# Per-image combine matmuls moved from fp32 to split float32r operands, with setup weights and operand buffers sharing memory

A Trainium2 kernel in raw Bass, reviewed for correctness before it was run.

## The reference

~~~python
import numpy as np
import jax
import jax.numpy as jnp
def _softmax(x, axis=-1):
    return jax.nn.softmax(x, axis=axis)
def _gelu(x):
    return jax.nn.gelu(x, approximate=True)
def _silu(x):
    return jax.nn.silu(x)
def _sigmoid(x):
    return jax.nn.sigmoid(x)
def _layernorm(x, axis=-1, eps=1e-5):
    m = jnp.mean(x, axis=axis, keepdims=True)
    v = jnp.var(x, axis=axis, keepdims=True)
    return (x - m) / jnp.sqrt(v + eps)
def _scatter_add(tgt, idx, src, axis=0):
    return tgt.at[idx].add(src)
def _segment_sum(src, seg, n):
    return jax.ops.segment_sum(src, seg, n)
kernel_name = 'mk_conv_preact_d1_conv_nhwc256_90a124'
def setup_inputs(seed: int = 0):
    np.random.seed(seed)
    _w = jnp.asarray
    def _rec_inputs():
        import jax
        import jax.numpy as jnp
        _gk = jax.random.key(seed)
        x = -0.0003929 + 0.9999 * jax.random.normal(jax.random.fold_in(_gk, 1), (16, 64, 64, 256), jnp.float32)
        return x
    x = _rec_inputs()
    def _L0_conv_setup():
        import jax, jax.numpy as jnp
        import numpy as np
        B, H, W, C = (16, 64, 64, 256)
        key = jax.random.key(seed)
        k1, k2, k3 = jax.random.split(key, 3)
        x = jax.random.normal(k1, (B, H, W, C), dtype=jnp.float32)
        W_qkv = jax.random.normal(k2, (C, 3 * C), dtype=jnp.float32) / np.sqrt(C)
        W_out = jax.random.normal(k3, (C, C), dtype=jnp.float32) / np.sqrt(C)
        b_out = jnp.zeros((C,), dtype=jnp.float32)
        return {'x': x, 'W_qkv': W_qkv, 'W_out': W_out, 'b_out': b_out}
    _L0_conv_all = _L0_conv_setup()
    _L0_conv_in = {k: v for k, v in _L0_conv_all.items() if k in ('W_qkv', 'W_out', 'b_out', )}
    del _L0_conv_all
    return {
        "x": x,
        "L0_conv_W_qkv": _L0_conv_in["W_qkv"],
        "L0_conv_W_out": _L0_conv_in["W_out"],
        "L0_conv_b_out": _L0_conv_in["b_out"],
    }
def reference(x, L0_conv_W_qkv, L0_conv_W_out, L0_conv_b_out):
    import jax
    import jax.numpy as jnp
    def _L0_conv_ref(x, W_qkv, W_out, b_out):
        import jax, jax.numpy as jnp
        import numpy as np
        B, H, W, C = (16, 64, 64, 256)
        b, h, w, c = x.shape
        n = h * w
        qkv = jnp.einsum('bhwc,cd->bhwd', x, W_qkv)
        q, k, v = jnp.split(qkv, 3, axis=-1)
        q = q.reshape(b, n, c).transpose(0, 2, 1)
        k = k.reshape(b, n, c).transpose(0, 2, 1)
        v = v.reshape(b, n, c).transpose(0, 2, 1)
        k = jax.nn.softmax(k, axis=-1)
        context = jnp.einsum('bdn,ben->bde', k, v)
        out = jnp.einsum('bde,bdn->ben', context, q)
        out = out.reshape(b, c, h, w).transpose(0, 2, 3, 1)
        return jnp.einsum('bhwc,cd->bhwd', out, W_out) + b_out
    def _gn(v, G=32, eps=1e-5):
        B_, H_, W_, C_ = v.shape
        g = v.reshape(B_, H_, W_, G, C_ // G)
        m = jnp.mean(g, axis=(1, 2, 4), keepdims=True)
        s = jnp.var(g, axis=(1, 2, 4), keepdims=True)
        return ((g - m) / jnp.sqrt(s + eps)).reshape(v.shape)
    def _ln_c(v, eps=1e-6):
        m = jnp.mean(v, axis=-1, keepdims=True)
        s = jnp.var(v, axis=-1, keepdims=True)
        return (v - m) / jnp.sqrt(s + eps)
    def _ln_t(v, eps=1e-5):
        m = jnp.mean(v, axis=-1, keepdims=True)
        s = jnp.var(v, axis=-1, keepdims=True)
        return (v - m) / jnp.sqrt(s + eps)
    def _to_tokens(v):
        B_, H_, W_, C_ = v.shape
        return v.reshape(B_, H_ * W_, C_)
    def _from_tokens(t, like):
        return t.reshape(like.shape)
    x = x + _L0_conv_ref(_gn(x), L0_conv_W_qkv, L0_conv_W_out, L0_conv_b_out)
    return x
_drawn_inputs = setup_inputs
def setup_inputs(seed=0):
    import zlib
    import numpy as np
    out = dict(_drawn_inputs(seed))
    spreads = {'L0_conv_b_out': (0.0, 0.1)}
    factors = {}
    for name, (base, spread) in spreads.items():
        noise = np.random.default_rng([zlib.crc32(name.encode()), seed]).standard_normal(out[name].shape)
        drawn = base * np.exp(spread * noise) if base else spread * noise
        out[name] = jnp.asarray(drawn.astype(out[name].dtype))
    for name, factor in factors.items():
        out[name] = (out[name] * factor).astype(out[name].dtype)
    return out
~~~

## The kernel before

This version passed the check below.

Parts that the change does not touch are left out, as marked.

~~~python
from contextlib import ExitStack
import concourse.bass as bass
from concourse import mybir
ALU = mybir.AluOpType
ACT = mybir.ActivationFunctionType
AX_X = mybir.AxisListType.X
F32 = mybir.dt.float32
F32R = mybir.dt.float32r
P = 128
GROUPS = 32
EPS = 1e-5
TILES = 4
CH = TILES * P
LATE = (6, 7)
TURN_ORDER = (4, 5, 6, 7, 0, 3, 1, 2)
DOUBLED = (3, 4, 5, 6, 7)
def build(nc: bass.Bass, x: bass.AP, w_qkv: bass.AP, w_out: bass.AP, b_out: bass.AP, out: bass.AP):
    B, H, W, C = x.shape
    NCH = H * W // CH
    CB = C // P
    GC = C // GROUPS
    assert CB == 2 and NCH == 8 and P % GC == 0
    x_chunks = x.rearrange("b h w c -> (b h w) c").rearrange("(g p t) c -> g p (t c)", p=P, t=TILES)
    out_chunks = out.rearrange("b h w c -> (b h w) c").rearrange("(g p t) c -> g p (t c)", p=P, t=TILES)
    with ExitStack() as ctx:
        def sb(name, shape, dt=F32):
            return ctx.enter_context(nc.sbuf_tensor(name, shape, dt))
        def psum(name, shape):
            return ctx.enter_context(nc.psum_tensor(name, shape, F32))
        def sem(name):
            return ctx.enter_context(nc.semaphore(name))
        x_nat = sb("x_nat", [P, NCH, TILES * C])
        xt_hi = sb("xt_hi", [P, NCH + len(DOUBLED), CB, CH], F32R)
        with nc.sbuf_tensor("x0t", [P, NCH, CB, CH], F32) as x0t:
            pass
        xt_lo = sb("xt_lo", [P, NCH + len(DOUBLED), CB, CH], F32R)
        x_hi = sb("x_hi", [P, 2, TILES * C], F32R)
        x_lo = sb("x_lo", [P, 2, TILES * C], F32R)
        e_dn = sb("e_dn", [P, 2, CB, CH])
        e_hi = sb("e_hi", [P, 2, 2 * C], F32R)
        e_lo = sb("e_lo", [P, 2, 2 * C], F32R)
        o_stage = sb("o_stage", [P, 2, TILES * C])
        w_stage = e_dn[:].rearrange("p a d n -> p (a d n)")
        wqkv = w_stage[:, 0:CB * 3 * C].rearrange("p (j n) -> p j n", j=CB)
        wo = w_stage[:, CB * 3 * C:CB * 4 * C].rearrange("p (j n) -> p j n", j=CB)
        wk = sb("wk", [P, CB, C])
        wq_t = sb("wq_t", [P, CB, C])
        wvo = sb("wvo", [P, CB, C])
        wq_sum = sb("wq_sum", [P, C])
        b_row = sb("b_row", [1, C])
        b_tile = sb("b_tile", [P, C])
        ones = sb("ones", [P, P])
        zero_eye = sb("zero_eye", [P, 3 * P])
        ident = zero_eye[:, P:2 * P]
        eye = [zero_eye[:, P:3 * P], zero_eye[:, 0:2 * P]]
        grp = sb("grp", [P, P])
        neg_half = sb("neg_half", [P, CB])
        bn = sb("bn", [P, CB, NCH, 6])
        mv = sb("mv", [P, CB, 2])
        wait_holder = sb("wait_holder", [P, 1])
        dev = sb("dev", [P, CB])
        var2 = sb("var2", [P, CB])
        neg_mean = sb("neg_mean", [P, CB])
        var_eps = sb("var_eps", [P, CB])
        rstd = sb("rstd", [P, CB])
        neg_mean_bc = sb("neg_mean_bc", [P, CB, P])
        wk_hi = sb("wk_hi", [P, CB, C], F32R)
        wk_lo = sb("wk_lo", [P, CB, C], F32R)
        wvo_r = sb("wvo_r", [P, CB, C])
        cmax = sb("cmax", [P, NCH, CB])
        neg_max = sb("neg_max", [P, NCH, CB])
        max_step = sb("max_step", [P, NCH, CB])
        alpha = sb("alpha", [P, NCH, CB])
        e_sum = sb("e_sum", [P, NCH, CB])
        z = sb("z", [P, CB])
        z_old = sb("z_old", [P, NCH, CB])
        rz = sb("rz", [P, CB])
        alpha_rz = sb("alpha_rz", [P, CB])
        acc = sb("acc", [P, CB, C])
        u_sb = sb("u_sb", [P, CB, C])
        m_full = acc
        m_hi = sb("m_hi", [P, CB, C], F32R)
        m_lo = sb("m_lo", [P, CB, C], F32R)
        m_diff = u_sb
        wv_t = u_sb
        bias = sb("bias", [P, C])
        ps_k = psum("ps_k", [P, 2, CB, CH])
        ps_t = psum("ps_t", [P, 2, 2 * C])
        ps_a = psum("ps_a", [P, 2, CB * C])
        def ps_keys(j):
            return ps_k[:, (j + 1) % 2, :, :]
        def ps_result(p):
            return ps_k[:, (p if p < 5 else p + 1) % 2, :, :]
        def ps_turn_0(p):
            return (ps_a, ps_t)[p % 2]
        def ps_turn(n):
            if n == 0:
                return ps_keys(NCH - 1)
            return (ps_t, ps_t, ps_a, ps_t, ps_a, ps_t, ps_a)[n - 1]
        w_loaded = sem("w_loaded")
        x_loaded = [sem(f"x_loaded{p}") for p in range(NCH)]
# ... lines 102 to 106 left out
        setup_ps = sem("setup_ps")
        setup_sb = sem("setup_sb")
        x0t_ps = sem("x0t_ps")
        x0t_full = sem("x0t_full")
        xt_ps_ready = sem("xt_ps_ready")
        xt_hi_ready = sem("xt_hi_ready")
        xt_lo_ready = sem("xt_lo_ready")
        mv_ready = sem("mv_ready")
        mean_ps = sem("mean_ps")
        mean_read = sem("mean_read")
        var2_ready = sem("var2_ready")
        var_ps = sem("var_ps")
        var_eps_ready = sem("var_eps_ready")
        rstd_ready = sem("rstd_ready")
        wk_hi_ready = sem("wk_hi_ready")
        wk_ready = sem("wk_ready")
        scaled_ready = sem("scaled_ready")
        k0_ready = sem("k0_ready")
        k_ready = sem("k_ready")
        cmax_ready = sem("cmax_ready")
        shift_ready = sem("shift_ready")
        step_ready = sem("step_ready")
        alpha_ready = sem("alpha_ready")
        e_ready = sem("e_ready")
        et_ready = sem("et_ready")
        e_hi_ready = sem("e_hi_ready")
        e_lo_ready = sem("e_lo_ready")
        x_hi_ready = sem("x_hi_ready")
        x_lo_ready = sem("x_lo_ready")
        a_ready = sem("a_ready")
        a_added = sem("a_added")
        z_old_ready = sem("z_old_ready")
        z_ready = sem("z_ready")
        rz_ready = sem("rz_ready")
        alpha_rz_ready = sem("alpha_rz_ready")
        a_scaled = sem("a_scaled")
        a_norm = sem("a_norm")
        u_ps = sem("u_ps")
        u_ready = sem("u_ready")
        m_ps = sem("m_ps")
        m_full_ready = sem("m_full_ready")
        m_hi_ready = sem("m_hi_ready")
        m_ready = sem("m_ready")
        m_diff_ready = sem("m_diff_ready")
        bias_ps = sem("bias_ps")
        bias_ready = sem("bias_ready")
        r5_half_read = sem("r5_half_read")
        r_ready = sem("r_ready")
        o_ready = sem("o_ready")
        halves = ((0, 0), (0, 1), (1, 0))
        def slot(p, parity):
            return NCH + DOUBLED.index(p) if parity and p in DOUBLED else p
        def image_pairs(engine, period):
            with engine.Fori(0, (B - 2) // 2) as i:
# ... lines 161 to 164 left out
        def _(sp):
# ... lines 166 to 180 left out
            def period(b, parity, first=False, last=False):
# ... lines 182 to 190 left out
                for p in range(3):
                    store(b, p)
            period(0, 0, first=True)
            image_pairs(sp, period)
            period(B - 1, 1, last=True)
# ... lines 196 to 200 left out
        def _(pool):
# ... lines 202 to 215 left out
            def rstd_of(b):
                pool.wait_ge(var_eps_ready, b + 1)
                nc.gpsimd.tensor_tensor(rstd[:], var_eps[:], neg_half[:], ALU.pow).then_inc(rstd_ready, 1)
            def add_bias(b, p):
                pool.wait_ge(r_read, b * NCH + (p + 1))
# ... lines 221 to 223 left out
                nc.gpsimd.tensor_tensor(o, o, bias[:].unsqueeze(1).broadcast_to([P, TILES, C]),
                                        ALU.add).then_inc(o_ready, 1)
            def take_diff(b):
                pool.wait_ge(m_full_ready, b + 1)
# ... lines 228 to 244 left out
            for p in range(2, NCH):
                pool.wait_ge(xt_hi_ready, p + 1)
                nc.gpsimd.tensor_tensor(xt_lo[:, p, :, :], x0t[:, p, :, :], xt_hi[:, p, :, :].bitcast(F32),
                                        ALU.subtract).then_inc(xt_lo_ready, 1)
            period(0, 0, first=True)
            image_pairs(pool, period)
            period(B - 1, 1, last=True)
        @block.tensor
        def _(pe):
            def transposes(to, p):
                for c in range(CB):
                    for t in range(TILES):
# ... lines 257 to 274 left out
            def stats_mean(b):
                pe.wait_ge(mv_ready, b + 1)
                nc.tensor.matmul(ps_t[:, 0, 0:CB], grp[:], mv[:, :, 0], start=True, stop=True).then_inc(mean_ps, 1)
            def stats_var(b):
                pe.wait_ge(var2_ready, b + 1)
                nc.tensor.matmul(ps_t[:, 1, 0:CB], grp[:], var2[:], start=True, stop=True).then_inc(var_ps, 1)
            def keys_part(parity, j, d, n, c):
                ws, xs = halves[n]
# ... lines 283 to 315 left out
            def turn_e(b, j, h):
                for d in range(CB):
                    if h == 0:
                        pe.wait_ge(e_ready, b * (CB * NCH) + (CB * j + d + 1))
                    for u in range(2):
                        t = 2 * h + u
                        last = nc.tensor.transpose(ps_t[:, h, u * C + d * P:u * C + (d + 1) * P],
                                                   e_dn[:, j % 2, d, t * P:(t + 1) * P], ident)
                last.then_inc(et_ready, 1)
            def gather(b, j, h):
# ... lines 326 to 330 left out
                for u in range(2):
                    t = 2 * h + u
                    for d in range(CB):
                        for n, (es, xs) in enumerate(halves):
                            first = h == 0 and u == 0 and d == 0 and n == 0
                            final = h == 1 and u == 1 and n == 2
                            last = nc.tensor.matmul(ps_a[:, j % 2, d * C:(d + 1) * C],
                                                    (e_hi, e_lo)[es][:, h, u * C + d * P:u * C + (d + 1) * P],
                                                    (x_hi, x_lo)[xs][:, j % 2, t * C:(t + 1) * C],
                                                    start=first, stop=final, skip_group_check=True)
                if h == 1:
                    last.then_inc(a_ready, 1)
            def attend(b, parity, first, last):
# ... lines 344 to 355 left out
                if not first:
                    pe.wait_ge(r5_half_read, b)
                    keys(b, parity, 1, after_5=True)
                if not first:
                    pe.wait_ge(xt_lo_ready, b * NCH + NCH)
                gather(b, 0, 0)
                for j in range(1, NCH - 1):
                    if first:
                        pe.wait_ge(xt_lo_ready, j + 2)
                    keys(b, parity, j + 1)
                    pe.wait_ge(e_lo_ready, b * (2 * NCH) + (2 * j - 1))
                    turn_e(b, j, 0)
                    gather(b, j - 1, 1)
                    turn_e(b, j, 1)
                    gather(b, j, 0)
            def combine_u(b):
                for c in range(CB):
                    for d in range(CB):
                        if c == 0:
                            pe.wait_ge(a_norm, b * CB + (d + 1))
                        last = nc.tensor.matmul(ps_a[:, c, 0:C], acc[:, d, c * P:(c + 1) * P],
                                                wq_t[:, d, :], start=(d == 0), stop=(d == CB - 1))
                    last.then_inc(u_ps, 1)
            def combine_m(b):
                pe.wait_ge(scaled_ready, b + 1)
                pe.wait_ge(u_ready, b + 1)
                for i in range(CB):
                    for c in range(CB):
                        last = nc.tensor.matmul(ps_a[:, i, 0:C], u_sb[:, c, i * P:(i + 1) * P],
                                                wvo_r[:, c, :], start=(c == 0), stop=(c == CB - 1))
                    last.then_inc(m_ps, 1)
            def bias_row(b):
                pe.wait_ge(m_diff_ready, b + 1)
                for c in range(CB):
                    last = nc.tensor.matmul(ps_k[:, 1, 0, 0:C], neg_mean_bc[:, c, :], m_diff[:, c, :],
                                            start=(c == 0), stop=(c == CB - 1))
                last.then_inc(bias_ps, 1)
            def emit(b, parity, p, t0=0, t1=TILES, first=False, last_image=False):
                read = o_ready if last_image else r_read
                if p == 5:
                    pe.wait_ge(read, b * NCH + 5)
                elif p in (2, 3, 4) and t0 == 0:
                    pe.wait_ge(read, b * NCH + (p - 1))
                elif p == 0 and not first:
                    pe.wait_ge(r_read, b * NCH)
                if p == 0:
                    pe.wait_ge(m_hi_ready, b + 1)
                if p == 1 and t0 == 0:
                    pe.wait_ge(bias_ready, b + 1)
                for t in range(t0, t1):
                    n = 0
                    for ms, xs in halves:
                        if p == 0 and t == 0 and ms == 1:
                            pe.wait_ge(m_ready, b + 1)
                        for c in range(CB):
                            last = nc.tensor.matmul(ps_result(p)[:, t // 2, (t % 2) * C:(t % 2 + 1) * C],
                                                    (xt_hi, xt_lo)[xs][:, slot(p, parity), c, t * P:(t + 1) * P],
                                                    (m_hi, m_lo)[ms][:, c, :],
                                                    start=(t % 2 == 0 and n == 0), stop=(n == 3 * CB - 1),
                                                    skip_group_check=True)
                            n += 1
                if t1 == TILES:
# ... lines 418 to 422 left out
            for i, first_col in enumerate((0, 2 * C)):
                for n in range(CB):
                    for c in range(CB):
                        last = nc.tensor.transpose(
                            ps_k[:, i, n, c * P:(c + 1) * P],
                            wqkv[:, c, first_col + n * P:first_col + (n + 1) * P], ident)
                last.then_inc(setup_ps, 1)
            for p in range(2, NCH):
                turn_0(p)
            pe.wait_ge(setup_sb, 3)
            for c in range(CB):
                for e in range(CB):
                    last = nc.tensor.matmul(ps_k[:, 0, c, 0:C], wv_t[:, e, c * P:(c + 1) * P], wo[:, e, :],
                                            start=(e == 0), stop=(e == CB - 1))
            last.then_inc(setup_ps, 1)
            for d in range(CB):
                nc.tensor.matmul(ps_k[:, 1, 0, 0:C], ones[:], wq_t[:, d, :], start=(d == 0), stop=(d == CB - 1))
            nc.tensor.matmul(ps_k[:, 1, 1, 0:C], ones[0:1, :], b_row[:], start=True, stop=True).then_inc(setup_ps, 1)
            stats_mean(0)
            stats_var(0)
            pe.wait_ge(setup_sb, 6)
            def period(b, parity, first=False, last=False):
                def next_turn(n):
                    if not last:
                        turn(b + 1, n)
                def late(p, half):
                    if not first:
                        emit(b - 1, 1 - parity, p, 2 * half, 2 * half + 2)
                def early(p, t0=0, t1=TILES):
                    emit(b, parity, p, t0, t1, first, last)
                attend(b, parity, first, last)
                late(6, 0)
                gather(b, NCH - 2, 1)
                turn_e(b, NCH - 1, 0)
                turn_e(b, NCH - 1, 1)
                next_turn(0)
                late(6, 1)
                gather(b, NCH - 1, 0)
                gather(b, NCH - 1, 1)
                next_turn(1)
                if not last:
                    pe.wait_ge(xt_lo_ready, b * NCH + (NCH + 1))
                late(7, 0)
                combine_u(b)
                late(7, 1)
                combine_m(b)
                next_turn(2)
                next_turn(3)
                early(0)
                bias_row(b)
                next_turn(4)
                early(1, 0, 2)
                next_turn(5)
                early(1, 2, 4)
                next_turn(6)
                early(2)
# ... lines 479 to 486 left out
                early(4, 1, 4)
            period(0, 0, first=True)
            image_pairs(pe, period)
            period(B - 1, 1, last=True)
            emit(B - 1, 1, 5, last_image=True)
            emit(B - 1, 1, 6)
            pe.wait_ge(o_ready, B * NCH - 2)
            emit(B - 1, 1, 7)
        @block.scalar
        def _(act):
            def full_0(p):
                act.wait_ge(x0t_ps, p + 1)
                nc.scalar.activation(x0t[:, p, :, :], ps_turn_0(p)[:], ACT.Copy).then_inc(x0t_full, 1)
            def high_0(p):
                act.wait_ge(x0t_full, p + 1)
                nc.scalar.activation(xt_hi[:, p, :, :], x0t[:, p, :, :],
                                     ACT.Copy).then_inc(xt_hi_ready, 1)
            def turn(b, parity, n):
                if n == NCH - 1:
                    act.wait_ge(bn_ready, b + 1)
                else:
                    act.wait_ge(xt_ps_ready, (b - 1) * NCH + (n + 1))
                nc.scalar.activation(xt_hi[:, slot(TURN_ORDER[n], parity), :, :], ps_turn(n)[:],
                                     ACT.Copy).then_inc(xt_hi_ready, 1)
            def e_high(b, j, h):
                act.wait_ge(et_ready, b * (2 * NCH) + (2 * j + h + 1))
                nc.scalar.activation(e_hi[:, h, :], ps_t[:, h, :], ACT.Copy).then_inc(e_hi_ready, 1)
            def x_high(b, j):
                if j >= 2:
                    act.wait_ge(a_ready, b * NCH + (j - 1))
                nc.scalar.activation(x_hi[:, j % 2, :], x_nat[:, j, :], ACT.Copy).then_inc(x_hi_ready, 1)
            def exps(b, j):
                act.wait_ge(shift_ready, b * NCH + (j + 1))
                for d in range(CB):
                    last = nc.scalar.activation(e_dn[:, j % 2, d, :], ps_keys(j)[:, d, :], ACT.Exp,
                                                bias=neg_max[:, j, d:d + 1], accum_out=e_sum[:, j, d:d + 1])
                    last.then_inc(e_ready, 1)
                if j >= 1:
                    act.wait_ge(step_ready, b * (NCH - 1) + j)
                    nc.scalar.activation(alpha[:, j, :], max_step[:, j, :], ACT.Exp).then_inc(alpha_ready, 1)
            def attend(b, parity, first, last):
                for p in range(NCH):
                    act.wait_ge(x_loaded[p], b * 16 + 16)
                for j in range(NCH):
                    if j >= 1:
# ... lines 532 to 539 left out
            def emit(b, p, first=False):
                act.wait_ge(r_ready, b * NCH + (p + 1))
                if not (first and p < 2):
                    act.wait_ge(stored[p % 2], b * (16 * NCH // 2) + 16 * (p // 2))
                if p == 5:
                    o = o_stage[:, 1, :].rearrange("p (g n) -> p g n", g=2)
                    nc.scalar.activation(o[:, 0, :], ps_result(5)[:, 0, :], ACT.Copy).then_inc(r5_half_read, 1)
                    nc.scalar.activation(o[:, 1, :], ps_result(5)[:, 1, :], ACT.Copy).then_inc(r_read, 1)
                    return
                nc.scalar.activation(o_stage[:, p % 2, :], ps_result(p).rearrange("p g n -> p (g n)"),
                                     ACT.Copy).then_inc(r_read, 1)
            def period(b, parity, first=False, last=False):
                def next_turn(n):
# ... lines 553 to 574 left out
            for p in range(2):
                full_0(p)
                high_0(p)
            for i, to in enumerate((wq_t, wv_t)):
                act.wait_ge(setup_ps, i + 1)
                nc.scalar.activation(to[:], ps_k[:, i, :, 0:C], ACT.Copy).then_inc(setup_sb, 1)
            nc.scalar.activation(wk[:], wqkv[:, :, C:2 * C], ACT.Copy).then_inc(setup_sb, 1)
            for p in range(2, NCH):
                full_0(p)
            high_0(2)
            act.wait_ge(setup_ps, 3)
            nc.scalar.activation(wvo[:], ps_k[:, 0, :, 0:C], ACT.Copy).then_inc(setup_sb, 1)
            act.wait_ge(setup_ps, 4)
            nc.scalar.activation(wq_sum[:], ps_k[:, 1, 0, 0:C], ACT.Copy).then_inc(setup_sb, 1)
            nc.scalar.activation(b_tile[:], ps_k[:, 1, 1, 0:C], ACT.Copy).then_inc(setup_sb, 1)
            for p in range(3, NCH):
                high_0(p)
            act.wait_ge(setup_sb, 6)
            period(0, 0, first=True)
            image_pairs(act, period)
            period(B - 1, 1, last=True)
        @block.vector
        def _(dve):
            def stats_0(p):
                dve.wait_ge(x0t_full, p + 1)
                for c in range(CB):
                    last = nc.vector.bn_stats(bn[:, c, p, :], x0t[:, p, c, :])
                if p == NCH - 1:
                    last.then_inc(bn_ready, 1)
            def low_0(p):
# ... lines 605 to 607 left out
                nc.vector.tensor_tensor(xt_lo[:, p, :, :], x0t[:, p, :, :],
                                        xt_hi[:, p, :, :].bitcast(F32), ALU.subtract).then_inc(xt_lo_ready, 1)
            def turn_stats(b, n):
                if n == NCH - 1:
# ... lines 612 to 618 left out
            def turn_low(b, parity, n):
                s = slot(TURN_ORDER[n], parity)
                nc.vector.tensor_tensor(xt_lo[:, s, :, :], ps_turn(n)[:], xt_hi[:, s, :, :].bitcast(F32),
                                        ALU.subtract).then_inc(xt_lo_ready, 1)
            def turn(b, parity, n):
                turn_stats(b, n)
                turn_low(b, parity, n)
            def stats(b, parity, first=False):
# ... lines 627 to 635 left out
                dve.wait_ge(mean_ps, b + 1)
                nc.vector.tensor_tensor(dev[:], mv[:, :, 0], ps_t[:, 0, 0:CB], ALU.subtract)
                nc.vector.tensor_scalar(neg_mean[:], ps_t[:, 0, 0:CB], -1.0, None, ALU.mult).then_inc(mean_read, 1)
                dve.wait_ge(mean_read, b + 1)
                for c in range(CB):
                    last = nc.vector.scalar_tensor_tensor(out=var2[:, c:c + 1], in0=dev[:, c:c + 1],
                                                          scalar=dev[:, c:c + 1], in1=mv[:, c, 1:2],
                                                          op0=ALU.mult, op1=ALU.add)
                last.then_inc(var2_ready, 1)
                if first:
                    low_0(0)
                dve.wait_ge(var_ps, b + 1)
                nc.vector.tensor_scalar(var_eps[:], ps_t[:, 1, 0:CB], EPS, None,
                                        ALU.add).then_inc(var_eps_ready, 1)
                dve.wait_ge(rstd_ready, b + 1)
                for c in range(CB):
                    nc.vector.tensor_scalar(wk_hi[:, c, :], wk[:, c, :], rstd[:, c:c + 1], None,
                                            ALU.mult).then_inc(wk_hi_ready, 1)
                dve.wait_ge(wk_hi_ready, b * CB + CB)
                for c in range(CB):
                    last = nc.vector.scalar_tensor_tensor(out=wk_lo[:, c, :], in0=wk[:, c, :],
                                                          scalar=rstd[:, c:c + 1], in1=wk_hi[:, c, :].bitcast(F32),
                                                          op0=ALU.mult, op1=ALU.subtract)
                last.then_inc(wk_ready, 1)
                if first:
                    low_0(1)
                else:
                    dve.wait_ge(xt_hi_ready, b * NCH + NCH)
                    turn_low(b, parity, NCH - 1)
            def scale(b):
                for c in range(CB):
                    nc.vector.tensor_scalar(wvo_r[:, c, :], wvo[:, c, :], rstd[:, c:c + 1], None, ALU.mult)
                    last = nc.vector.tensor_scalar(neg_mean_bc[:, c, :], ones[:], neg_mean[:, c:c + 1], None,
                                                   ALU.mult)
                last.then_inc(scaled_ready, 1)
            def chunk_max(b, j):
                if j == 0:
                    dve.wait_ge(k0_ready, b + 1)
                    nc.vector.tensor_reduce(cmax[:, 0, 0:1], ps_keys(0)[:, 0, :], AX_X, ALU.max)
                    dve.wait_ge(k_ready, b * NCH + 1)
                    nc.vector.tensor_reduce(cmax[:, 0, 1:2], ps_keys(0)[:, 1, :], AX_X, ALU.max).then_inc(
                        cmax_ready, 1)
                    return
                dve.wait_ge(k_ready, b * NCH + (j + 1))
                nc.vector.tensor_reduce(cmax[:, j, :], ps_keys(j), AX_X, ALU.max).then_inc(cmax_ready, 1)
            def shift(b, j):
                dve.wait_ge(cmax_ready, b * NCH + (j + 1))
                if j == 0:
                    nc.vector.tensor_scalar(neg_max[:, 0, :], cmax[:, 0, :], -1.0, None,
                                            ALU.mult).then_inc(shift_ready, 1)
                    return
                nc.vector.scalar_tensor_tensor(out=neg_max[:, j, :], in0=cmax[:, j, :], scalar=-1.0,
                                               in1=neg_max[:, j - 1, :], op0=ALU.mult,
                                               op1=ALU.min).then_inc(shift_ready, 1)
                dve.wait_ge(shift_ready, b * NCH + (j + 1))
                nc.vector.tensor_tensor(max_step[:, j, :], neg_max[:, j, :], neg_max[:, j - 1, :],
                                        ALU.subtract).then_inc(step_ready, 1)
            def e_low(b, j, h):
                dve.wait_ge(e_hi_ready, b * (2 * NCH) + (2 * j + h + 1))
                nc.vector.tensor_tensor(e_lo[:, h, :], ps_t[:, h, :], e_hi[:, h, :].bitcast(F32),
                                        ALU.subtract).then_inc(e_lo_ready, 1)
            def add_z(b, j):
                if j == 0:
# ... lines 699 to 702 left out
                dve.wait_ge(z_ready, b * NCH + j)
                nc.vector.tensor_tensor(z_old[:, j, :], z[:], alpha[:, j, :], ALU.mult).then_inc(z_old_ready, 1)
                dve.wait_ge(z_old_ready, b * (NCH - 1) + j)
                nc.vector.tensor_tensor(z[:], z_old[:, j, :], e_sum[:, j, :], ALU.add).then_inc(z_ready, 1)
            def add_a(b, j):
                add_z(b, j)
                dve.wait_ge(a_ready, b * NCH + (j + 1))
                if j == 0:
                    nc.vector.tensor_copy(acc[:], ps_a[:, 0, :].rearrange("p (d c) -> p d c", d=CB)).then_inc(
                        a_added, 1)
                    return
                dve.wait_ge(a_added, b * (NCH - 1) + j)
                for d in range(CB):
                    last = nc.vector.scalar_tensor_tensor(out=acc[:, d, :], in0=acc[:, d, :],
                                                          scalar=alpha[:, j, d:d + 1],
                                                          in1=ps_a[:, j % 2, d * C:(d + 1) * C],
                                                          op0=ALU.mult, op1=ALU.add)
                last.then_inc(a_added, 1)
            def scale_a(b):
                add_z(b, NCH - 1)
                dve.wait_ge(z_ready, b * NCH + NCH)
                nc.vector.reciprocal(rz[:], z[:]).then_inc(rz_ready, 1)
                dve.wait_ge(rz_ready, b + 1)
                nc.vector.tensor_tensor(alpha_rz[:], alpha[:, NCH - 1, :], rz[:],
                                        ALU.mult).then_inc(alpha_rz_ready, 1)
                dve.wait_ge(alpha_rz_ready, b + 1)
                dve.wait_ge(a_added, b * (NCH - 1) + (NCH - 1))
                for d in range(CB):
                    last = nc.vector.tensor_scalar(acc[:, d, :], acc[:, d, :], alpha_rz[:, d:d + 1], None, ALU.mult)
                last.then_inc(a_scaled, 1)
            def finish_a(b):
                dve.wait_ge(a_scaled, b + 1)
                dve.wait_ge(a_ready, b * NCH + NCH)
                for d in range(CB):
                    nc.vector.scalar_tensor_tensor(out=acc[:, d, :], in0=ps_a[:, (NCH - 1) % 2, d * C:(d + 1) * C],
                                                   scalar=rz[:, d:d + 1], in1=acc[:, d, :],
                                                   op0=ALU.mult, op1=ALU.add).then_inc(a_norm, 1)
            def x_low(b, j):
                dve.wait_ge(x_hi_ready, b * NCH + (j + 1))
                nc.vector.tensor_tensor(x_lo[:, j % 2, :], x_nat[:, j, :], x_hi[:, j % 2, :].bitcast(F32),
                                        ALU.subtract).then_inc(x_lo_ready, 1)
            def attend(b, parity, first, last):
                for j in range(NCH):
                    if j == 1:
                        e_low(b, 0, 0)
                        e_low(b, 0, 1)
                    chunk_max(b, j)
                    if j >= 2:
                        e_low(b, j - 1, 0)
# ... lines 752 to 764 left out
                e_low(b, NCH - 1, 1)
                scale_a(b)
                if not last:
                    turn(b + 1, 1 - parity, 0)
                finish_a(b)
            def take_u(b):
                for c in range(CB):
                    dve.wait_ge(u_ps, b * CB + (c + 1))
                    last = nc.vector.scalar_tensor_tensor(out=u_sb[:, c, :], in0=wq_sum[:],
                                                          scalar=neg_mean[:, c:c + 1],
                                                          in1=ps_a[:, c, 0:C],
                                                          op0=ALU.mult, op1=ALU.add)
                last.then_inc(u_ready, 1)
            def take_m(b):
                for i in range(CB):
                    dve.wait_ge(m_ps, b * CB + (i + 1))
                    last = nc.vector.scalar_tensor_tensor(out=m_full[:, i, :], in0=ps_a[:, i, 0:C],
                                                          scalar=rstd[:, i:i + 1], in1=eye[i],
                                                          op0=ALU.mult, op1=ALU.add)
                last.then_inc(m_full_ready, 1)
                dve.wait_ge(m_full_ready, b + 1)
                nc.vector.tensor_copy(m_hi[:], m_full[:]).then_inc(m_hi_ready, 1)
                dve.wait_ge(m_hi_ready, b + 1)
                nc.vector.tensor_tensor(m_lo[:], m_full[:], m_hi[:].bitcast(F32), ALU.subtract).then_inc(m_ready, 1)
            def bias_row(b, first):
                dve.wait_ge(bias_ps, b + 1)
                if not first:
                    dve.wait_ge(o_ready, b * NCH)
                nc.vector.tensor_tensor(bias[:], ps_k[:, 1, 0, 0:C], b_tile[:], ALU.add).then_inc(bias_ready, 1)
            def emit(b, p):
                dve.wait_ge(r_ready, b * NCH + (p + 1))
                if p == 0:
                    dve.wait_ge(bias_ready, b + 1)
                dve.wait_ge(stored[p % 2], b * (16 * NCH // 2) + 16 * (p // 2))
                nc.vector.tensor_tensor(o_stage[:, p % 2, :].rearrange("p (g t c) -> p g t c", g=2, c=C),
                                        ps_result(p).rearrange("p g (t c) -> p g t c", c=C),
                                        bias[:].unsqueeze(1).unsqueeze(1).broadcast_to([P, 2, TILES // 2, C]),
                                        ALU.add).then_inc(o_ready, 1)
            for p in range(NCH - 1):
                stats_0(p)
            dve.wait_ge(setup_sb, 6)
            stats(0, 0, first=True)
            def period(b, parity, first=False, last=False):
                attend(b, parity, first, last)
                if not last:
                    turn_stats(b + 1, 1)
                take_u(b)
                if not last:
                    turn_low(b + 1, 1 - parity, 1)
                take_m(b)
                if not last:
                    turn(b + 1, 1 - parity, 2)
                    turn_stats(b + 1, 3)
                bias_row(b, first)
                if not last:
# ... lines 820 to 822 left out
                    stats(b + 1, 1 - parity)
            period(0, 0, first=True)
            image_pairs(dve, period)
            period(B - 1, 1, last=True)
            for p in range(NCH):
                emit(B - 1, p)
_INS = ["x", "L0_conv_W_qkv", "L0_conv_W_out", "L0_conv_b_out"]
def kernel(**inputs):
# ... lines 831 to 835 left out
    for name in _INS:
        a = np.ascontiguousarray(inputs[name])
        arrays[f"in_{name}_dram"] = a
        args.append(nc.dram_tensor(f"in_{name}_dram", a.shape, mybir.dt.from_np(a.dtype), kind="ExternalInput").ap())
    o = nc.dram_tensor("out_0_dram", inputs["x"].shape, F32, kind="ExternalOutput").ap()
# ... lines 841 to 844 left out
~~~

## The change

The two small per-image products, context times Wq and that result times Wv·Wout, ran as fp32 matmuls. They now run as three float32r products each (hi·hi, hi·lo, lo·hi) accumulated in PSUM. The weight halves are split once in setup, and the activation halves are split per image into `e_hi` and `e_lo`, which are idle at that point. The rstd scaling moves from the weights to `u`, so `wvo_r` disappears, and the fp32 weights borrow `acc` and `u_sb` during setup to save SBUF.

~~~diff
--- before.py
+++ after.py
@@ -43,10 +43,12 @@
         w_stage = e_dn[:].rearrange("p a d n -> p (a d n)")
         wqkv = w_stage[:, 0:CB * 3 * C].rearrange("p (j n) -> p j n", j=CB)
         wo = w_stage[:, CB * 3 * C:CB * 4 * C].rearrange("p (j n) -> p j n", j=CB)
         wk = sb("wk", [P, CB, C])
-        wq_t = sb("wq_t", [P, CB, C])
-        wvo = sb("wvo", [P, CB, C])
+        wq_hi = sb("wq_hi", [P, CB, C], F32R)
+        wq_lo = sb("wq_lo", [P, CB, C], F32R)
+        wvo_hi = sb("wvo_hi", [P, CB, C], F32R)
+        wvo_lo = sb("wvo_lo", [P, CB, C], F32R)
         wq_sum = sb("wq_sum", [P, C])
         b_row = sb("b_row", [1, C])
         b_tile = sb("b_tile", [P, C])
         ones = sb("ones", [P, P])
@@ -65,9 +67,8 @@
         rstd = sb("rstd", [P, CB])
         neg_mean_bc = sb("neg_mean_bc", [P, CB, P])
         wk_hi = sb("wk_hi", [P, CB, C], F32R)
         wk_lo = sb("wk_lo", [P, CB, C], F32R)
-        wvo_r = sb("wvo_r", [P, CB, C])
         cmax = sb("cmax", [P, NCH, CB])
         neg_max = sb("neg_max", [P, NCH, CB])
         max_step = sb("max_step", [P, NCH, CB])
         alpha = sb("alpha", [P, NCH, CB])
@@ -77,13 +78,17 @@
         rz = sb("rz", [P, CB])
         alpha_rz = sb("alpha_rz", [P, CB])
         acc = sb("acc", [P, CB, C])
         u_sb = sb("u_sb", [P, CB, C])
+        acc_hi, u_hi = (e_hi[:, i, :].rearrange("p (j n) -> p j n", j=CB) for i in range(2))
+        acc_lo, u_lo = (e_lo[:, i, :].rearrange("p (j n) -> p j n", j=CB) for i in range(2))
         m_full = acc
         m_hi = sb("m_hi", [P, CB, C], F32R)
         m_lo = sb("m_lo", [P, CB, C], F32R)
         m_diff = u_sb
+        wq_t = acc
         wv_t = u_sb
+        wvo = u_sb
         bias = sb("bias", [P, C])
         ps_k = psum("ps_k", [P, 2, CB, CH])
         ps_t = psum("ps_t", [P, 2, 2 * C])
         ps_a = psum("ps_a", [P, 2, CB * C])
@@ -120,8 +125,9 @@
         rstd_ready = sem("rstd_ready")
         wk_hi_ready = sem("wk_hi_ready")
         wk_ready = sem("wk_ready")
         scaled_ready = sem("scaled_ready")
+        w_low_ready = sem("w_low_ready")
         k0_ready = sem("k0_ready")
         k_ready = sem("k_ready")
         cmax_ready = sem("cmax_ready")
         shift_ready = sem("shift_ready")
@@ -140,9 +146,13 @@
         rz_ready = sem("rz_ready")
         alpha_rz_ready = sem("alpha_rz_ready")
         a_scaled = sem("a_scaled")
         a_norm = sem("a_norm")
+        acc_hi_ready = sem("acc_hi_ready")
+        acc_lo_ready = sem("acc_lo_ready")
         u_ps = sem("u_ps")
+        u_full_ready = sem("u_full_ready")
+        u_hi_ready = sem("u_hi_ready")
         u_ready = sem("u_ready")
         m_ps = sem("m_ps")
         m_full_ready = sem("m_full_ready")
         m_hi_ready = sem("m_hi_ready")
@@ -367,26 +377,29 @@
                     turn_e(b, j, 0)
                     gather(b, j - 1, 1)
                     turn_e(b, j, 1)
                     gather(b, j, 0)
+            def combine(to, left, right, low_ready, target, done):
+                for ws in (0, 1):
+                    if ws == 1:
+                        pe.wait_ge(low_ready, target)
+                    for i in range(CB):
+                        for xs in ((0, 1), (0,))[ws]:
+                            for j in range(CB):
+                                last = nc.tensor.matmul(to[:, i, 0:C], left[ws][:, j, i * P:(i + 1) * P],
+                                                        right[xs][:, j, :], start=(ws == 0 and xs == 0 and j == 0),
+                                                        stop=(ws == 1 and j == CB - 1), skip_group_check=True)
+                        if ws == 1:
+                            last.then_inc(done, 1)
             def combine_u(b):
-                for c in range(CB):
-                    for d in range(CB):
-                        if c == 0:
-                            pe.wait_ge(a_norm, b * CB + (d + 1))
-                        last = nc.tensor.matmul(ps_a[:, c, 0:C], acc[:, d, c * P:(c + 1) * P],
-                                                wq_t[:, d, :], start=(d == 0), stop=(d == CB - 1))
-                    last.then_inc(u_ps, 1)
+                pe.wait_ge(acc_hi_ready, b + 1)
+                combine(ps_a, (acc_hi, acc_lo), (wq_hi, wq_lo), acc_lo_ready, b + 1, u_ps)
             def combine_m(b):
-                pe.wait_ge(scaled_ready, b + 1)
-                pe.wait_ge(u_ready, b + 1)
-                for i in range(CB):
-                    for c in range(CB):
-                        last = nc.tensor.matmul(ps_a[:, i, 0:C], u_sb[:, c, i * P:(i + 1) * P],
-                                                wvo_r[:, c, :], start=(c == 0), stop=(c == CB - 1))
-                    last.then_inc(m_ps, 1)
+                pe.wait_ge(u_hi_ready, b + 1)
+                combine(ps_a, (u_hi, u_lo), (wvo_hi, wvo_lo), u_ready, b + 1, m_ps)
             def bias_row(b):
                 pe.wait_ge(m_diff_ready, b + 1)
+                pe.wait_ge(scaled_ready, b + 1)
                 for c in range(CB):
                     last = nc.tensor.matmul(ps_k[:, 1, 0, 0:C], neg_mean_bc[:, c, :], m_diff[:, c, :],
                                             start=(c == 0), stop=(c == CB - 1))
                 last.then_inc(bias_ps, 1)
@@ -439,9 +452,9 @@
                 nc.tensor.matmul(ps_k[:, 1, 0, 0:C], ones[:], wq_t[:, d, :], start=(d == 0), stop=(d == CB - 1))
             nc.tensor.matmul(ps_k[:, 1, 1, 0:C], ones[0:1, :], b_row[:], start=True, stop=True).then_inc(setup_ps, 1)
             stats_mean(0)
             stats_var(0)
-            pe.wait_ge(setup_sb, 6)
+            pe.wait_ge(setup_sb, 8)
             def period(b, parity, first=False, last=False):
                 def next_turn(n):
                     if not last:
                         turn(b + 1, n)
@@ -462,8 +475,10 @@
                 next_turn(1)
                 if not last:
                     pe.wait_ge(xt_lo_ready, b * NCH + (NCH + 1))
                 late(7, 0)
+                if first:
+                    pe.wait_ge(w_low_ready, 2)
                 combine_u(b)
                 late(7, 1)
                 combine_m(b)
                 next_turn(2)
@@ -583,14 +598,17 @@
                 full_0(p)
             high_0(2)
             act.wait_ge(setup_ps, 3)
             nc.scalar.activation(wvo[:], ps_k[:, 0, :, 0:C], ACT.Copy).then_inc(setup_sb, 1)
+            nc.scalar.activation(wvo_hi[:], ps_k[:, 0, :, 0:C], ACT.Copy).then_inc(setup_sb, 1)
+            act.wait_ge(setup_sb, 3)
+            nc.scalar.activation(wq_hi[:], wq_t[:], ACT.Copy).then_inc(setup_sb, 1)
             act.wait_ge(setup_ps, 4)
             nc.scalar.activation(wq_sum[:], ps_k[:, 1, 0, 0:C], ACT.Copy).then_inc(setup_sb, 1)
             nc.scalar.activation(b_tile[:], ps_k[:, 1, 1, 0:C], ACT.Copy).then_inc(setup_sb, 1)
             for p in range(3, NCH):
                 high_0(p)
-            act.wait_ge(setup_sb, 6)
+            act.wait_ge(setup_sb, 8)
             period(0, 0, first=True)
             image_pairs(act, period)
             period(B - 1, 1, last=True)
         @block.vector
@@ -663,9 +681,8 @@
                     dve.wait_ge(xt_hi_ready, b * NCH + NCH)
                     turn_low(b, parity, NCH - 1)
             def scale(b):
                 for c in range(CB):
-                    nc.vector.tensor_scalar(wvo_r[:, c, :], wvo[:, c, :], rstd[:, c:c + 1], None, ALU.mult)
                     last = nc.vector.tensor_scalar(neg_mean_bc[:, c, :], ones[:], neg_mean[:, c:c + 1], None,
                                                    ALU.mult)
                 last.then_inc(scaled_ready, 1)
             def chunk_max(b, j):
@@ -733,11 +750,17 @@
             def finish_a(b):
                 dve.wait_ge(a_scaled, b + 1)
                 dve.wait_ge(a_ready, b * NCH + NCH)
                 for d in range(CB):
-                    nc.vector.scalar_tensor_tensor(out=acc[:, d, :], in0=ps_a[:, (NCH - 1) % 2, d * C:(d + 1) * C],
-                                                   scalar=rz[:, d:d + 1], in1=acc[:, d, :],
-                                                   op0=ALU.mult, op1=ALU.add).then_inc(a_norm, 1)
+                    last = nc.vector.scalar_tensor_tensor(out=acc[:, d, :],
+                                                          in0=ps_a[:, (NCH - 1) % 2, d * C:(d + 1) * C],
+                                                          scalar=rz[:, d:d + 1], in1=acc[:, d, :],
+                                                          op0=ALU.mult, op1=ALU.add)
+                last.then_inc(a_norm, 1)
+                dve.wait_ge(a_norm, b + 1)
+                nc.vector.tensor_copy(acc_hi, acc[:]).then_inc(acc_hi_ready, 1)
+                dve.wait_ge(acc_hi_ready, b + 1)
+                nc.vector.tensor_tensor(acc_lo, acc[:], acc_hi.bitcast(F32), ALU.subtract).then_inc(acc_lo_ready, 1)
             def x_low(b, j):
                 dve.wait_ge(x_hi_ready, b * NCH + (j + 1))
                 nc.vector.tensor_tensor(x_lo[:, j % 2, :], x_nat[:, j, :], x_hi[:, j % 2, :].bitcast(F32),
                                         ALU.subtract).then_inc(x_lo_ready, 1)
@@ -773,8 +796,18 @@
                     last = nc.vector.scalar_tensor_tensor(out=u_sb[:, c, :], in0=wq_sum[:],
                                                           scalar=neg_mean[:, c:c + 1],
                                                           in1=ps_a[:, c, 0:C],
                                                           op0=ALU.mult, op1=ALU.add)
+                last.then_inc(u_full_ready, 1)
+                dve.wait_ge(u_full_ready, b + 1)
+                for c in range(CB):
+                    last = nc.vector.tensor_scalar(u_hi[:, c, :], u_sb[:, c, :], rstd[:, c:c + 1], None, ALU.mult)
+                last.then_inc(u_hi_ready, 1)
+                dve.wait_ge(u_hi_ready, b + 1)
+                for c in range(CB):
+                    last = nc.vector.scalar_tensor_tensor(out=u_lo[:, c, :], in0=u_sb[:, c, :],
+                                                          scalar=rstd[:, c:c + 1], in1=u_hi[:, c, :].bitcast(F32),
+                                                          op0=ALU.mult, op1=ALU.subtract)
                 last.then_inc(u_ready, 1)
             def take_m(b):
                 for i in range(CB):
                     dve.wait_ge(m_ps, b * CB + (i + 1))
@@ -801,10 +834,13 @@
                                         bias[:].unsqueeze(1).unsqueeze(1).broadcast_to([P, 2, TILES // 2, C]),
                                         ALU.add).then_inc(o_ready, 1)
             for p in range(NCH - 1):
                 stats_0(p)
-            dve.wait_ge(setup_sb, 6)
+            dve.wait_ge(setup_sb, 8)
             stats(0, 0, first=True)
+            nc.vector.tensor_tensor(wq_lo[:], wq_t[:], wq_hi[:].bitcast(F32), ALU.subtract).then_inc(w_low_ready, 1)
+            nc.vector.tensor_tensor(wvo_lo[:], wvo[:], wvo_hi[:].bitcast(F32), ALU.subtract).then_inc(w_low_ready, 1)
+            dve.wait_ge(w_low_ready, 2)
             def period(b, parity, first=False, last=False):
                 attend(b, parity, first, last)
                 if not last:
                     turn_stats(b + 1, 1)
~~~

## The check

The check is the build for the chip, then a run in the instruction-level simulator with its race detector on. The run must end, and the outputs must be finite and agree with the reference within bounds. The ways it can end:

A. it passes
B. a data race: two accesses to the same memory (SBUF, PSUM or DRAM) that nothing orders, a PSUM bank conflict among them
C. a semaphore race: a wait that different increments can meet, or an increment or clear that is not ordered with a wait and can change what the wait sees
D. deadlock or hang: instructions wait on each other for ever, whether the build finds the cycle, the simulator stops, or the run times out
E. NaN or inf turns up in an output or on the way
F. wrong values: finite, but they differ from the reference by more than the check allows
G. a read of memory that was never written or still holds another tile's data, or an access out of bounds
H. the build refuses the kernel: no space, an operand or instruction that the hardware rules do not allow, or a check of the builder such as low-precision accumulation
I. the chip stops the program with an error

## The review, before the run

**`e_hi`/`e_lo` borrowed as `acc_hi`, `u_hi`, `acc_lo`, `u_lo`.** This is the riskiest part.
- Old readers: PE `gather(b, 7, 0/1)`. `finish_a` runs `dve.wait_ge(a_ready, b * NCH + NCH)` before it writes `acc_hi`. That increment sits on the last matmul of `gather(b, 7, 1)`, so both halves are free.
- ACT's writes and DVE's `e_low` reads precede those gathers through `e_hi_ready` and `e_lo_ready`.
- Next writer: `e_high(b+1, 0, h)` waits on `et_ready`. PE raises that in `turn_e0(b+1)`, after `combine_u(b)` and `combine_m(b)` in PE order. `e_low(b+1, …)` follows from `e_hi_ready`.
- No extra increment reaches `e_lo_ready` or `e_hi_ready`.

**`acc` as `wq_t`.**
- ACT writes it (`setup_sb` 1). PE reads it for `wq_sum` (`setup_ps` 4), ACT reads it for `wq_hi`, and DVE reads it for `wq_lo`.
- The first overwrite is DVE's `add_a(0, 0)`. DVE has passed `setup_sb` 8 by then, which implies `setup_ps` 4, and `w_low_ready` 2.
- After setup no code shown reads `wq_t`. PE no longer reads `acc` either, so `take_m` may overwrite it.

**`u_sb` as `wv_t`, then `wvo`.**
- ACT overwrites `wv_t` only after `act.wait_ge(setup_ps, 3)`, which is on the last matmul that reads it.
- `wvo_lo` reads it on DVE before `take_u(0)`.
- Pool's `m_diff` write waits for `m_full_ready`, which follows `u_ready`, PE and `m_ps`.

**`setup_sb` counts.** The increments are `wq_t` 1, `wv_t` 2, `wk` 3, `wvo` 4, `wvo_hi` 5, `wq_hi` 6, `wq_sum` 7 and `b_tile` 8, all from ACT in order. The three final waits moved from 6 to 8. PE's wait for 3 keeps its meaning. ACT's own wait for 3 covers `wq_t` and cannot block.

**Other counts.**
- `a_norm`, `acc_hi_ready`, `acc_lo_ready`, `u_full_ready`, `u_hi_ready` and `u_ready` each rise once per image against waits of `b + 1`.
- `u_ps` and `m_ps` still rise twice, because `combine` increments only when `ws == 1`, once per `i`.
- `w_low_ready` reaches 2, and PE waits for 2 in the first period before any low weight half is read.

**PSUM.**
- `combine` opens one group in `ps_a[:, 0]` and one in `ps_a[:, 1]`. Each is a full 2 KiB bank, so the second `start` does not clear the first's written bits; the Trainium skill's PSUM page gives the zero region as one bank.
- Each bank gets six matmuls: one start, and one stop on the last.
- `take_u` reads bank 0 after its final matmul, while PE works on bank 1.
- `combine_m` overwrites `ps_a` only after `u_hi_ready`, which follows `u_full_ready` and so both PSUM reads.
- The third setup read of `ps_k[:, 0]`, for `wvo_hi`, ends before PE passes `setup_sb` 8.

**Deadlock.** `finish_a` needs only gathers that PE has already issued. PE then needs `acc_lo_ready`, DVE needs `u_ps`, PE needs `u_ready`, and DVE needs `m_ps`. `scaled_ready` moved to PE's `bias_row`, its only remaining consumer, and DVE raises it before the combine. No cycle exists.

**rstd and algebra.** `u_sb[:, c, :] * rstd[:, c]` scales the contraction partition exactly as `wvo_r` did. `rstd` for image b+1 is written only after `var_eps_ready`, which DVE raises in its later `stats(b + 1)`. `neg_mean_bc` is rewritten after DVE has waited for `bias_ps`.

**Operands and numerics.** Every float32r operand is written through a float32r view. The 128-column stationary and 256-column moving shapes match `gather`. Only lo·lo is dropped, as in the other split products. Same-engine reads after writes in `finish_a` and `take_u` have waits.

**SBUF space.** This deserves the least trust. The large tensors take 176 KiB per partition. The rest comes to about 30.3 KiB, 2 KiB more than before, for roughly 206.3 KiB. The Trainium skill's SBUF page puts the usable size at about 208 KiB. It fits with under 2 KiB to spare, unless the allocator pads small tensors heavily. An unseen user of `a_norm` or `setup_sb` in the omitted lines is the other residual doubt.

Chances: A 0.88, B 0.04, C 0.01, D 0.02, E 0.005, F 0.015, G 0.005, H 0.02, I 0.005.

Forecast: A

## The result

The version passed the check.

## Which parts matter

Each of these was run through the same check:

- the change without its part at lines 443 to 587 (from `pe.wait_ge(setup_sb, 6)`) of the kernel before: deadlocked ("DeadlockException: Deadlock detected! / simulate(): machine quiescent with 14 timeline(s) still parked — deadlock: /   core 0 I-3726: parked on SemWait { wait: SyncWait { sync_type: semaphore, id: 116, ant_name: Some("setup_sb"), wait_mode: sem_ge_imm, wait_value: Some(8), wait_reg: None }, receive_overhead_ns: 4 }")
- the change without its part at lines 737 to 807 (from `nc.vector.scalar_tensor_tensor(out=acc[:, d, :], in0=ps_a[:, (NCH - 1)`) of the kernel before: deadlocked ("DeadlockException: Deadlock detected! / simulate(): machine quiescent with 26 timeline(s) still parked — deadlock: /   core 0 I-1091: parked on SemWait { wait: SyncWait { sync_type: semaphore, id: 132, ant_name: Some("w_low_ready"), wait_mode: sem_ge_imm, wait_value: Some(2), wait_reg: None }, receive_overhead_ns: 12 }")

## Why

The change reuses live buffers and renumbers a shared semaphore. The buffers are kept apart mostly by existing waits, and the semaphore by three final waits moved from 6 to 8.

**`e_hi` and `e_lo` as combine operands.** PE's `gather(b, 7, 0)` and `gather(b, 7, 1)` are the last readers before reuse. `finish_a` has `dve.wait_ge(a_ready, b * NCH + NCH)` ahead of its write to `acc_hi`, and that count comes from the last matmul of the second gather. For the next image, `e_high` waits on `et_ready`, which PE raises only in `turn_e0` and `turn_e`, after both combines in its program order. Writing `acc_hi` before the `a_ready` wait would race with those matmuls (not run).

**`acc` and `u_sb` as setup weights.** `wvo` replaces `wv_t` in `u_sb` only after `act.wait_ge(setup_ps, 3)`, the count on the last matmul that reads `wv_t`. DVE reads `wq_t` and `wvo` for the low halves, then runs `dve.wait_ge(w_low_ready, 2)` before `period(0, 0, first=True)`. `add_a(0, 0)` and `take_u(0)` overwrite the two buffers after it. Without that DVE wait, `take_u(0)` would still follow PE's `w_low_ready` wait through `u_ps` (not run).

**`setup_sb`.** ACT raises it eight times: `wq_t`, `wv_t`, `wk`, `wvo`, `wvo_hi`, `wq_hi`, `wq_sum`, `b_tile`. The new increments land in the middle, so a final wait left at 6 would end after `wq_hi`. If both PE's and DVE's final waits stayed at 6, PE could write the first keys into `ps_keys(0)`, which is `ps_k[:, 1]`, while ACT still reads its two banks for `wq_sum` and `b_tile`, unless a wait in the lines left out prevents it (not run).

**PSUM.** `combine` puts `ws` outside `i`, so two accumulation groups are open together. They lie in `ps_a[:, 0]` and `ps_a[:, 1]`, 512 fp32 each, one full bank. The Trainium skill's PSUM page says a starting matmul clears the written bits of its whole bank in the quadrants it writes, here all four. Both groups in one bank would therefore lose the first group's partial sums (not run).

**Numbers.** `rstd` multiplies the contraction index of the second product, so scaling `u_sb` equals the old scaling of `wvo`. `u_lo` is the scaled value minus `u_hi`, and of the four partial products lo·lo is the one left out.

**First run with a part left out.** It removes ACT's two new copies and the new ACT wait for 3 between them, PE's move from 6 to 8 and PE's `w_low_ready` wait. In code order, all of ACT's remaining `setup_sb` increments, six in number, stand before its own `act.wait_ge(setup_sb, 8)`; DVE's wait for 8 stands before `stats(0, 0, first=True)`. Nothing is left to raise 7 or 8, so both waits are unsatisfiable. The tool names `setup_sb` with value 8.

**Second run.** It removes the DVE side: the splits in `finish_a` and `take_u`, DVE's move from 6 to 8, and the two `w_low_ready` increments with DVE's wait for them. PE's `pe.wait_ge(w_low_ready, 2)` stands before `combine_u(0)`, and its only producers are gone. The tool names `w_low_ready` with value 2.

**Not settled.** Both runs remove producers and leave their waiters, so they show that the parts belong together. They test neither the aliasing order, nor a final wait of 6 on PE or ACT with eight increments, nor the bank placement. The second run did carry DVE's final wait at 6 with eight increments; its message names the deadlock and no race. PE's own `w_low_ready` wait looks already implied by `acc_hi_ready`, which DVE raises after its own wait; this was not run either. No run shows the error margin or any gain in speed.

## On a chip

The pass leaves open how closely silicon's float32r products match the simulator's when lo·lo is dropped; nothing shown measures this. By the code, the new DVE reads of values DVE has just written are each preceded by a semaphore wait; the Trainium skill's VectorE page reports stale reads on the chip between consecutive DVE instructions without one.

## The review in hindsight

The forecast was right. The deciding step was following each borrowed buffer from its last old reader to its next writer, above all tying the write of `acc_hi` to the wait on `a_ready`. Listing the eight `setup_sb` increments by name was the other useful step, and the first run with a part left out agrees that six increments cannot meet a wait for 8.

The `w_low_ready` line stated both the count and its waiter, which is where the second such run stopped.

At least one statement had no printed line behind it: that DVE raises `scaled_ready` "before the combine". The body of `scale(b)` is printed, but its call is not, so "No cycle exists" rested partly on code left out above. The pass closes the question for this program.

The place given least trust was SBUF space, estimated at about 206.3 KiB against 208 KiB. The build accepted it, so the doubt was fair and is now settled.

## What to carry to other kernels

When increments are inserted in the middle of a shared counting semaphore, list every increment in order and recheck each wait's meaning; a wait for a total the remaining code cannot reach deadlocks, as a run above shows. When a new wait is added, confirm that all its producers are present too. When an accumulation loop keeps several groups open, check that no group starts in a PSUM bank and quadrant where another group is still open, because a starting matmul clears the written bits of the whole bank in every quadrant it writes.
